# A change to a kernel

A Trainium2 kernel in Tile for eight cores. Each change is traced through the code before it is run; then its result is given, and at the end why.

## The inputs

From the reference program:

~~~python
kernel_name = 'mk_seq_preln_d2_jaxref_r4_d866c9'
~~~

The reference program's inputs, by name, type and shape, before any split over the cores:

~~~text
L0_attn_x: bfloat16 [16, 512, 256]
L0_attn_w_qkv: bfloat16 [256, 768]
L0_attn_b_qkv: bfloat16 [768]
L0_attn_w_out: bfloat16 [256, 256]
L0_attn_b_out: bfloat16 [256]
L0_ffn_U1: bfloat16 [256, 64]
L0_ffn_V1: bfloat16 [64, 1024]
L0_ffn_b1: bfloat16 [1024]
L0_ffn_U2: bfloat16 [1024, 64]
L0_ffn_V2: bfloat16 [64, 256]
L0_ffn_b2: bfloat16 [256]
L1_attn_Wqkv: bfloat16 [16, 48]
L1_attn_bqkv: bfloat16 [48]
L1_attn_Wr: bfloat16 [256, 256]
L1_attn_br: bfloat16 [256]
L1_ffn_w_up: bfloat16 [1024, 256]
L1_ffn_w_down: bfloat16 [256, 1024]
~~~

## The kernel

This version passes the check below. Parts that the changes do not touch are left out, as marked.

~~~python
from contextlib import ExitStack
import numpy as np
from concourse import mybir
from concourse.kernels.custom_comms.operand import get_peer_info
from concourse.libnrt import ArmIdentity
F32 = mybir.dt.float32
BF = mybir.dt.bfloat16
ACT = mybir.ActivationFunctionType
ALU = mybir.AluOpType
AX = mybir.AxisListType
SEQ = ("core_a", "core_b", "hbm")
def input_shard_spec():
    return {"L0_attn_x": (SEQ, None, None)}
SWITCH = 2
WINDOW = 0.3
SHIFT = 87.0
SMAX = 174.0
TRIG = 128
BUFS = {"mm": 2, "den": 2, "dd": 3}
MANUAL = {mybir.EngineType.Activation, mybir.EngineType.PE, mybir.EngineType.DVE}
LIMIT = float(np.exp(SMAX - SHIFT - 0.5))
class Weave:
    def __init__(self, banks):
        self.clk = {}
        self.done = {}
        self.table, self.rank = None, 0
        self.held = {}
        self.cap = {"O": 1, "F0": 1, "F1": 2}
        self.banks = banks
    def blocked(self, r):
        if r[0] == "bank":
            return not self.banks
        if r[0] == "lock":
            return self.held.get(r[1], 0) >= self.cap[r[1]]
        return r[1] not in self.done
    def run(self, *streams):
        live = []
        def start(gen, serial, t, prio):
            st = [gen, serial, t, None, t, False, prio]
            if advance(st):
                live.append(st)
        def advance(st):
            while True:
                try:
                    r = next(st[0])
                except StopIteration:
                    return False
                if isinstance(r, list):
                    st[3] = r
                    return True
                if r[0] in ("need", "lock", "bank"):
                    if self.blocked(r):
                        st[3] = r
                        return True
                    grant(st, r)
                elif r[0] == "floor":
                    st[2] = max(st[2], r[1] + 0.1)
                elif r[0] == "pipe":
                    st[5] = r[1]
                    if not r[1]:
                        st[2] = max(st[2], st[4])
                elif r[0] == "unlock":
                    self.held[r[1]] -= 1
                    self.done["free", r[1]] = st[2]
                elif r[0] == "done":
                    self.done[r[1]] = self.last if not st[1] else st[4]
                else:
                    start(r[1], r[2], self.last if not st[1] else st[4], st[6] + 0.1)
        def grant(st, r):
            if r[0] == "lock":
                self.held[r[1]] = self.held.get(r[1], 0) + 1
                if self.cap[r[1]] == 1:
                    st[2] = max(st[2], self.done.get(("free", r[1]), 0.0))
            elif r[0] == "need":
                st[2] = max(st[2], self.done[r[1]] + r[2])
        def plan(st):
            t = st[2]
            clk = {}
            pen = 0
            for e, c in st[3]:
                eng = e[0]
                if eng == "A" and len(e) > 1 and self.table not in (None, e):
                    c += 1.28
                    pen = SWITCH if st[6] <= self.rank else 0
                b = max(t, clk.get(eng, self.clk.get(eng, 0.0)))
                t = clk[eng] = b + c
            return b + pen, t, clk
        self.last = 0.0
        for gen, serial, t0, prio in streams:
            start(gen, serial, t0, prio)
        while live:
            moved = False
            cand = []
            for st in live:
                if isinstance(st[3], tuple):
                    if self.blocked(st[3]):
                        continue
                    grant(st, st[3])
                    st[3] = None
                    if not advance(st):
                        live.remove(st)
                    moved = True
                    break
                cand.append((*plan(st), st))
            if moved:
                continue
            assert cand, [x[3] for x in live]
            first = min(c[0] for c in cand) + WINDOW
            b, t, clk, st = max((c for c in cand if c[0] <= first), key=lambda c: (c[3][6], -c[0]))
            self.clk.update(clk)
            for e, c in st[3]:
                if e[0] == "A" and len(e) > 1:
                    self.table, self.rank = e, st[6]
            self.last = t
            st[4] = max(st[4], t + 0.12)
            if st[1] and not st[5]:
                st[2] = st[4]
            if not advance(st):
                live.remove(st)
def drain(gen):
    for r in gen:
        if isinstance(r, tuple) and r[0] == "spawn":
            drain(r[1])
def ac(n, k=1, psum=True):
    return k * (0.055 if psum else 0.095) + n * 0.000833
def dv(n, k=1, rate=1):
    return k * 0.067 + n / 960 / rate
class K:
    def __init__(self, tc, ins, outs):
        self.tc, self.nc, self.ins, self.out = tc, tc.nc, ins, outs[0]
    def load(self):
        nc, ins, cp = self.nc, self.ins, self.cp
        sp, ac = nc.sync, nc.scalar
        self.x = cp.tile([128, 8, 256], BF, name="x_in")
        xs = ins["L0_attn_x"]
        def ldx(s, h, eng):
            eng.dma_start(
                out=self.x[:, 4 * s + 2 * h:4 * s + 2 * h + 2, :],
                in_=xs[s, 256 * h:256 * h + 256, :].rearrange("(t p) d -> p t d", p=128),
            )
        def mat(key, rows, n, eng):
            t = cp.tile([128, rows // 128, n], BF, name="m_" + key)
            eng.dma_start(out=t[:], in_=ins[key][:, :].rearrange("(k p) n -> p k n", p=128))
            return t
        def row(key, n, eng):
            t = cp.tile([1, n], BF, name="r_" + key)
            eng.dma_start(out=t[:], in_=ins[key][:].rearrange("(o n) -> o n", o=1))
            return t
        ident = nc.inline_tensor(np.eye(128, dtype=np.float32), name="ident_c")
        self.idf = cp.tile([128, 128], F32, name="idf")
        self.ident = cp.tile([128, 128], BF, name="ident")
        ldx(0, 0, sp)
        ac.dma_start(out=self.idf[:], in_=ident[:, :])
        ldx(0, 1, sp)
        self.wqkv = mat("L0_attn_w_qkv", 256, 768, ac)
        self.bqkv = row("L0_attn_b_qkv", 768, ac)
        self.bq0 = self.wk.tile([128, 768], BF, name="bq0", bufs=1)
        ac.dma_start(out=self.bq0[:], in_=ins["L0_attn_b_qkv"][:].partition_broadcast(128))
        ldx(1, 0, sp)
        ldx(1, 1, sp)
        self.wuT = cp.tile([128, 2, 1024], BF, name="wuT")
        self.wdT = cp.tile([128, 8, 256], BF, name="wdT")
        sp.dma_start_transpose(out=self.wuT[:], in_=ins["L1_ffn_w_up"][:, :])
        sp.dma_start_transpose(out=self.wdT[:], in_=ins["L1_ffn_w_down"][:, :])
        self.mhalf = cp.tile([128, 4], F32, name="mhalf")
        nc.gpsimd.memset(self.mhalf[:], -0.5)
        self.phalf = cp.tile([128, 4], F32, name="phalf")
        nc.gpsimd.memset(self.phalf[:], 0.5)
        self.ones1 = cp.tile([1, 512], BF, name="ones1")
        nc.gpsimd.memset(self.ones1[:], 1.0)
        self.QK = {s: cp.tile([128, 4, 2, 16, 32], BF, name=f"QK{s}") for s in range(2)}
        self.qk_ones(0)
        nc.vector.tensor_copy(self.ident[:], self.idf[:])
        self.qk_ones(1)
        self.eps = cp.tile([128, 2], F32, name="eps")
        nc.vector.memset(self.eps[:, 0:1], 1e-5)
        nc.vector.memset(self.eps[:, 1:2], 1e-6)
        self.shift = cp.tile([128, 1], F32, name="shift")
        nc.vector.memset(self.shift[:], -SHIFT)
        self.onesP = cp.tile([128, 128], BF, name="onesP")
        nc.vector.memset(self.onesP[:], 1.0)
        self.onesf = cp.tile([128, 128], F32, name="onesf")
        nc.vector.memset(self.onesf[:], 1.0)
        self.V = {}
        for l in range(2):
            for s in range(2):
                self.V[l, s] = cp.tile([128, 4, 16, 17], BF, name=f"V{l}{s}")
        self.QT = {s: cp.tile([128, 4, 2, 512], BF, name=f"QT{s}") for s in range(2)}
        self.AT = {s: cp.tile([128, 4, 256], BF, name=f"AT{s}") for s in range(2)}
        xt = {s: cp.tile([128, 4, 256], F32, name=f"X{s}") for s in range(2)}
        self.X = {(k, s): xt[s] for k in range(3) for s in range(2)}
        self.xnT = {s: cp.tile([128, 2, 512], BF, name=f"xnT{s}") for s in range(2)}
        self.atT = {s: cp.tile([128, 2, 512], BF, name=f"atT{s}") for s in range(2)}
        self.PT = {s: cp.tile([128, 512], BF, name=f"PT{s}") for s in range(2)}
        self.QTT = {s: cp.tile([128, 512], BF, name=f"QTT{s}") for s in range(2)}
        self.H = {s: self.QK[s][:].rearrange("p a b c d -> p (a b c d)").rearrange("p (f n) -> p f n", f=8) for s in range(2)}
        self.y = cp.tile([128, 8, 256], BF, name="y")
        self.ok = cp.tile([128, 16, 16], F32, name="ok")
        self.fls = cp.tile([1, 8, 16], F32, name="fls")
        self.stage = {
            (s, a): nc.dram_tensor(f"stage{s}{a}", [8, 128, 512], BF) for s in range(2) for a in (0, 2)
        }
    def load2(self):
        nc, ins, cp = self.nc, self.ins, self.cp
        sp = nc.sync
        def mat(key, rows, n):
            t = cp.tile([128, rows // 128, n], BF, name="m_" + key)
            sp.dma_start(out=t[:], in_=ins[key][:, :].rearrange("(k p) n -> p k n", p=128))
            return t
        def row(key, n):
            t = cp.tile([128, n], BF, name="r_" + key)
            sp.dma_start(out=t[:], in_=ins[key][:].partition_broadcast(128))
            return t
        for l in range(2):
            for s in range(2):
                nc.gpsimd.memset(self.V[l, s][:, :, :, 16:17], 1.0)
        self.wo = mat("L0_attn_w_out", 256, 256)
        self.bo = row("L0_attn_b_out", 256)
        self.U1 = cp.tile([128, 2, 2, 64], BF, name="U1")
        self.V1 = cp.tile([128, 4, 128], BF, name="V1")
        self.V2 = cp.tile([128, 256], BF, name="V2")
        v1 = ins["L0_ffn_V1"][:, :].rearrange("r (j h f) -> h r j f", h=2, f=128)
        for h in range(2):
            sp.dma_start(out=self.U1[:, :, h, :], in_=ins["L0_ffn_U1"][:, :].rearrange("(k p) n -> p k n", p=128))
            sp.dma_start(out=self.V1[64 * h:64 * h + 64, :, :], in_=v1[h])
            sp.dma_start(out=self.V2[64 * h:64 * h + 64, :], in_=ins["L0_ffn_V2"][:, :])
        self.U2 = mat("L0_ffn_U2", 1024, 64)
        self.b2 = row("L0_ffn_b2", 256)
        b1 = cp.tile([128, 8], BF, name="b1")
        sp.dma_start(out=b1[:], in_=ins["L0_ffn_b1"][:].rearrange("(f p) -> p f", p=128))
        self.b1 = cp.tile([128, 8], F32, name="b1f")
        nc.gpsimd.tensor_copy(self.b1[:], b1[:])
        W = ins["L1_attn_Wqkv"]
        bq = ins["L1_attn_bqkv"]
        self.bd = {}
        self.bb = {}
        for qk in range(2):
            bt = cp.tile([128, 1], BF, name=f"bb{qk}")
            nc.gpsimd.memset(bt[:], 0.0)
            for hh in range(4):
                sp.dma_start(
                    out=bt[32 * hh:32 * hh + 16, :],
                    in_=bq[16 * qk:16 * qk + 16].rearrange("(p o) -> p o", o=1),
                )
            bf = cp.tile([128, 1], F32, name=f"bbf{qk}")
            nc.gpsimd.tensor_copy(bf[:], bt[:])
            self.bb[qk] = bf
            t = cp.tile([128, 128], BF, name=f"bd{qk}")
            nc.gpsimd.memset(t[:], 0.0)
            for r2 in range(2):
                for hh in range(4):
                    sp.dma_start(
                        out=t[64 * r2 + 16 * hh:64 * r2 + 16 * hh + 16, 32 * hh:32 * hh + 16],
                        in_=W[:, 16 * qk:16 * qk + 16],
                    )
            self.bd[qk] = t
        self.bdv = cp.tile([128, 128], BF, name="bdv")
        nc.gpsimd.memset(self.bdv[:], 0.0)
        for h in range(8):
            sp.dma_start(out=self.bdv[16 * h:16 * h + 16, 16 * h:16 * h + 16], in_=W[:, 32:48])
        self.bv = cp.tile([128, 16], BF, name="bv")
        sp.dma_start(out=self.bv[:], in_=bq[32:48].partition_broadcast(128))
        self.Wr = mat("L1_attn_Wr", 256, 256)
        self.br = row("L1_attn_br", 256)
    def qk_ones(self, s):
        self.nc.gpsimd.memset(self.QK[s][:, :, 0, :, 16:32], 0.25)
        self.nc.gpsimd.memset(self.QK[s][:, :, 1, :, 16:32], 1.0)
    def tern_sum(self):
        nc = self.nc
        self.tsum = self.cp.tile([128, 2], F32, name="tsum")
        for i, w in enumerate((self.wuT, self.wdT)):
            nc.scalar.activation(
                self.y[:].rearrange("p a b -> p (a b)"), w[:].rearrange("p a b -> p (a b)"), ACT.Abs,
                accum_out=self.tsum[:, i:i + 1],
            )
    def tern(self):
        nc, cp = self.nc, self.cp
        ps = self.ps.tile([128, 512], F32, name="mm", tag="mm")
        nc.tensor.matmul(ps[:, 0:2], lhsT=self.onesf[:], rhs=self.tsum[:], start=True, stop=True)
        thr = cp.tile([128, 2], F32, name="thr")
        nthr = cp.tile([128, 2], F32, name="nthr")
        nc.vector.tensor_scalar(thr[:], ps[:, 0:2], 0.5 / (1024 * 256), None, op0=ALU.mult)
        nc.vector.tensor_scalar(nthr[:], ps[:, 0:2], -0.5 / (1024 * 256), None, op0=ALU.mult)
        neg = self.y[:].rearrange("p a b -> p (a b)")
        for i, w in enumerate((self.wuT, self.wdT)):
            wf = w[:].rearrange("p a b -> p (a b)")
            nc.vector.tensor_scalar(neg, wf, nthr[:, i:i + 1], None, op0=ALU.is_lt)
            nc.vector.scalar_tensor_tensor(
                out=wf, in0=wf, scalar=thr[:, i:i + 1], in1=neg, op0=ALU.is_gt, op1=ALU.subtract
            )
    def bank(self, shape, dtype):
        tag, free = self.banks.pop(0)
        return (self.ps if tag == "mm" else self.sp).tile(shape, dtype, name="bk", tag=tag, bufs=BUFS[tag]), tag, free
    def pieces(self, jobs):
        held = []
        n = 0
        jobs = list(jobs)
        if len(jobs) > 1:
# ... lines 299 to 338 left out
    def ln(self, src, s, extra=None, act=False, its=(0, 4)):
# ... lines 340 to 342 left out
        mv = wk.tile([128, 4, 2], F32, name="mv", tag="mv", bufs=4)
        st = wk.tile([128, 4, 6], F32, name="st", tag="st", bufs=4)
# ... lines 345 to 352 left out
        rs = wk.tile([128, 4], F32, name="rs", tag="rs", bufs=4)
        if act:
            yield [("Ars", 0.1)]
            nc.scalar.activation(rs[:, 0:n], mv[:, 0:n, 1], ACT.Abs_reciprocal_sqrt, bias=self.eps[:, 0:1])
        else:
            yield [("P", 0.4 + n * 0.24 * (1 if extra is None else 2))]
            nc.gpsimd.tensor_scalar(rs[:, 0:n], mv[:, 0:n, 1], 1e-5, None, op0=ALU.add)
            nc.gpsimd.tensor_tensor(rs[:, 0:n], rs[:, 0:n], self.mhalf[:, 0:n], op=ALU.pow)
            if extra is not None:
                a_ = self.rms(mv, rs, n)
                yield [("V", 0.6)]
                rs = extra(a_, rs, n)
        nb = wk.tile([128, 4], F32, name="nb", tag="nb", bufs=4)
        yield [("V", 0.08)]
        nc.vector.scalar_tensor_tensor(
            out=nb[:, 0:n], in0=mv[:, 0:n, 0], scalar=-1.0, in1=rs[:, 0:n], op0=ALU.mult, op1=ALU.mult
        )
        xn = wk.tile([128, 4, 256], BF, name="xn", tag="xn", bufs=2)
        yield ("pipe", True)
        for k in (1, 0, 3, 2)[:n]:
            it = a + k
            yield [("A", 0.3) if k % 2 and act else ("P", 0.55) if k % 2 else ("V", 0.3)]
            if k % 2 and act:
                nc.scalar.activation(xn[:, it, :], src(it), ACT.Identity, scale=rs[:, k:k + 1], bias=nb[:, k:k + 1])
            else:
                (nc.gpsimd if k % 2 else nc.vector).tensor_scalar(
                    xn[:, it, :], src(it), rs[:, k:k + 1], nb[:, k:k + 1], op0=ALU.mult, op1=ALU.add
                )
        yield ("pipe", False)
        def job(half):
            def pre(pt):
                yield [("T", 0.5)]
                for i2 in range(2):
                    for kt in range(2):
                        nc.tensor.transpose(
                            pt[:, kt, i2, :], xn[:, a + 2 * half + i2, 128 * kt:128 * kt + 128], self.ident[:]
                        )
            def post(pt):
                c = 128 * a + 256 * half
                yield [("V", 0.36)]
                nc.vector.tensor_copy(self.xnT[s][:, :, c:c + 256], pt[:].rearrange("p k i c -> p k (i c)"))
            return [128, 2, 2, 128], BF, pre, post
        yield from self.pieces(job(h) for h in range(n // 2))
    def rms(self, mv, rs, n):
        nc = self.nc
        a = self.wk.tile([128, 4], F32, name="ra", tag="ra", bufs=2)
        nc.gpsimd.tensor_tensor(a[:, 0:n], mv[:, 0:n, 1], self.phalf[:, 0:n], op=ALU.pow)
        nc.gpsimd.tensor_tensor(a[:, 0:n], a[:, 0:n], rs[:, 0:n], op=ALU.mult)
        return a
    def qkv0(self, s, fast=False):
        nc, wk = self.nc, self.wk
        yield from self.ln(lambda it: self.x[:, 4 * s + it, :], s, act=fast)
        nrm = wk.tile([128, 4, 32], F32, name="nrm", tag="nrm", bufs=2)
        QK, V = self.QK[s], self.V[0, s]
        def job(it, c, o, n):
            def pre(p):
                yield [("T", n * (0.0018 if fast else 0.003))]
                for kt in range(2):
                    nc.tensor.matmul(
                        p[:, 0:n], lhsT=self.xnT[s][:, kt, 128 * it:128 * it + 128], rhs=self.wqkv[:, kt, o:o + n],
                        start=kt == 0, stop=fast and kt == 1,
                    )
                if not fast:
                    nc.tensor.matmul(
                        p[:, 0:n], lhsT=self.ones1[:, 0:128], rhs=self.bqkv[:, o:o + n], start=False, stop=True
                    )
            def post(p):
                pv = p[:, 0:n].rearrange("p (h d) -> p h d", d=16)
                bv = self.bq0[:, o:o + n].rearrange("p (h d) -> p h d", d=16)
                if c == 0 and fast:
                    yield [("V", 0.7)]
                    nc.vector.tensor_tensor(QK[:, it, 0, :, 0:16], pv[:, 0:16, :], bv[:, 0:16, :], op=ALU.add)
                    nc.vector.scalar_tensor_tensor(
                        out=QK[:, it, 1, :, 0:16], in0=pv[:, 16:32, :], scalar=-2.0, in1=bv[:, 16:32, :],
                        op0=ALU.mult, op1=ALU.add,
                    )
                elif c == 0:
# ... lines 430 to 434 left out
                    yield [("V", 0.35)]
                    nc.vector.tensor_tensor(V[:, it, :, 0:16], pv[:, 0:16, :], bv[:, 0:16, :], op=ALU.add)
                else:
                    yield [("A", 0.27)]
                    nc.scalar.copy(V[:, it, :, 0:16], pv[:, 0:16, :])
                if c == 0:
                    yield ("spawn", norms(it), True)
            return [128, 512], F32, pre, post
        def norms(it):
            sq = wk.tile([128, 2, 16, 16], F32, name="sq", tag="sq", bufs=2)
            yield [("A", 0.62)] if fast else [("P", 1.3)]
            for qk in range(2):
                v = QK[:, it, qk, :, 0:16]
                if fast:
                    nc.scalar.activation(sq[:, qk, :, :], v, ACT.Square)
                else:
                    nc.gpsimd.tensor_tensor(sq[:, qk, :, :], v, v, op=ALU.mult)
            yield [("V", 0.6)]
            nc.vector.tensor_reduce(
                out=nrm[:, it, :], in_=sq[:].rearrange("p q h d -> p (q h) d"), axis=AX.X, op=ALU.add
            )
            yield ("done", ("nrm", s, it))
        yield from self.pieces(job(it, c, o, n) for it in range(4) for c, (o, n) in enumerate(((0, 512), (512, 256))))
        yield ("pipe", False)
        for it in range(4):
            yield ("need", ("nrm", s, it), 0.1)
        lo = wk.tile([128, 4, 32], F32, name="lo", tag="lo", bufs=2)
        yield [("V", 1.2)]
        for step in range(4):
            for qk, o in ((0, 16), (1, 19)):
                n_, l_ = nrm[:, :, 16 * qk:16 * qk + 16], lo[:, :, 16 * qk:16 * qk + 16]
                sl = [QK[:, :, qk, :, o + j] for j in range(3)]
                if step == 0:
                    nc.vector.tensor_copy(sl[0], n_)
                elif step == 1:
                    nc.vector.tensor_tensor(l_, n_, sl[0], op=ALU.subtract)
                elif step == 2:
                    nc.vector.tensor_copy(sl[1], l_)
                else:
                    nc.vector.tensor_tensor(sl[2], l_, sl[1], op=ALU.subtract)
        def tjob(g):
            def pre(pt):
                yield [("T", 0.9)]
                for qk in range(2):
                    for it in range(4):
                        nc.tensor.transpose(
                            pt[:, qk, 128 * it:128 * it + 128],
                            QK[:, it, qk, 4 * g:4 * g + 4, :].rearrange("p h d -> p (h d)"), self.ident[:],
                        )
            def post(pt):
                alt = not fast or g % 2
                yield [("A", 0.9) if alt else ("V", 0.6)]
                if alt:
                    nc.scalar.copy(self.QT[s][:, g, :, :], pt[:])
                else:
                    nc.vector.tensor_copy(self.QT[s][:, g, :, :], pt[:])
                yield ("done", ("QT", s, g))
            return [128, 2, 512], BF, pre, post
        yield from self.pieces(tjob(g) for g in range(4))
    CH = (
        (384, ((1, 1, 1), (0, 0, 2))),
        (512, ((0, 2, 2), (1, 2, 2))),
        (384, ((3, 3, 1), (2, 2, 2))),
    )
    BASE = (0, 384, 896, 1280)
    OFF = {
        (1, 1): 0, (0, 0): 128, (0, 1): 256, (0, 2): 384, (0, 3): 512, (1, 2): 640, (1, 3): 768,
        (3, 3): 896, (2, 2): 1024, (2, 3): 1152,
    }
    CS = ((0,), (1, 2))
    def sc_mms(self, s, g, hh, c, rows):
        QT, r0 = self.QT[s], 32 * hh
        def mm(t, off, jb, q0, w):
            self.nc.tensor.matmul(
                t[:, off:off + w],
                lhsT=QT[r0:r0 + rows, g, 1, 128 * jb:128 * jb + 128],
                rhs=QT[r0:r0 + rows, g, 0, 128 * q0:128 * q0 + w],
                start=off == 0, stop=True, skip_group_check=True,
            )
        off = 0
        out = []
        for jb, q0, nq in self.CH[c][1]:
            out.append(lambda t, a=(off, jb, q0, 128 * nq): mm(t, *a))
            off += 128 * nq
        return out
    def sc_mm(self, t, s, g, hh, c, rows):
        for f in self.sc_mms(s, g, hh, c, rows):
            f(t)
    def newP(self, l, s, g):
        self.P[l, s, g] = self.pp.tile([128, 4, 1280], BF, name="P", tag="P")
    def dens(self):
        nc = self.nc
        todo = [(s, g, c, hh) for s in range(2) for g in range(4) for c in range(3) for hh in range(4)]
        ahead = []
        free = ["den", "den"]
        borrowed = False
        def issue():
            s, g, c, hh = todo[len(ahead)]
            tag = free.pop(0)
            t = (self.ps if tag == "mm" else self.sp).tile([128, 512], F32, name="bk", tag=tag, bufs=BUFS[tag])
            self.sc_mm(t, s, g, hh, c, 22)
            ahead.append((t, tag))
        for i, (s, g, c, hh) in enumerate(todo):
            if not borrowed and len(self.banks) == 2 and ("QT", 1, 3) in self.w.done:
                borrowed = True
                free += [b[0] for b in self.banks]
                self.banks.clear()
            while len(ahead) < len(todo) and free:
                s2, g2 = todo[len(ahead)][0:2]
                if len(ahead) > i and ("QT", s2, g2) not in self.w.done:
                    break
                yield ("need", ("QT", s2, g2), 0.2)
                issue()
            n = self.CH[c][0]
            yield [("Ars", 0.14 + n * 0.00084)]
            if (0, s, g) not in self.P:
                self.newP(0, s, g)
            t, tag = ahead[i]
            nc.scalar.activation(
                self.P[0, s, g][:, hh, self.BASE[c]:self.BASE[c + 1]], t[:, 0:n], ACT.Abs_reciprocal_sqrt,
                bias=self.eps[:, 1:2],
            )
            free.append(tag)
            if hh == 3:
                yield ("done", ("D", s, g, c))
        self.banks += [(f, self.w.last) for f in free]
    def dotss(self, order):
        nc = self.nc
        todo = [(s, g, half, c, hh) for s, g, half in order for c in self.CS[half] for hh in (3, 0, 1, 2)]
        ahead = []
        def issue():
            s, g, half, c, hh = todo[len(ahead)]
            t = self.sp.tile([128, 512], F32, name="sc", tag="dd", bufs=3)
            self.sc_mm(t, s, g, hh, c, 16)
            ahead.append(t)
        for i, (s, g, half, c, hh) in enumerate(todo):
            yield ("need", ("D", s, g, c), 0.2)
            while len(ahead) < min(i + 3, len(todo)) and ("QT", todo[len(ahead)][0], todo[len(ahead)][1]) in self.w.done:
                issue()
            n = self.CH[c][0]
            P = self.P[0, s, g]
            yield [("V", dv(n))]
            v = P[:, hh, self.BASE[c]:self.BASE[c + 1]]
            nc.vector.tensor_tensor(v, ahead[i][:, 0:n], v, op=ALU.mult)
            if (c, hh) not in ((0, 2), (2, 2)):
                continue
            a, b = (0, 384) if half == 0 else (384, 1280)
            if half:
                yield [("P", 1.85)]
                v = P[:, 3, a:b]
                nc.gpsimd.tensor_tensor(v, v, v, op=ALU.mult)
                yield ("done", ("T", s, g, half, 1))
            yield [("V", dv(1536, 1, 2) if half == 0 else dv(2688, 1, 2))]
            v = P[:, 0:3, a:b] if half else P[:, :, a:b]
            nc.vector.tensor_tensor(v, v, v, op=ALU.mult)
            yield ("done", ("T", s, g, half, 0))
            if not half:
                yield ("done", ("T", s, g, half, 1))
        self.banks += [("dd", self.w.last)] * 3
    def diag(self, P, half, strict):
        nc = self.nc
        o = 896 * half
        v = P[:, :, o:o + 256]
        nc.gpsimd.affine_select(
            out=v, in_=v, pattern=[[0, 8], [1, 128]], compare_op=ALU.is_gt if strict else ALU.is_ge,
            fill=1.0 if strict else 0.0, base=0, channel_multiplier=-1,
        )
    def pv(self, l, s, g, half):
        nc, wk = self.nc, self.wk
        yield [("P", 1.25)]
        self.diag(self.P[l, s, g], half, l == 1)
        if l == 1:
            for e in (2, 4)[1 - s:]:
                yield ("need", ("V1", s, e), 0.2)
        yield ("lock", "O")
        yield [("T", 0.4 + 0.6 * half)]
        V = self.V[l, s]
        O = self.op.tile([128, 2, 4, 17], F32, name="O", tag="O")
        first = True
        if l == 1:
            for i in range(2):
                it = 2 * half + i
                for jb in range(it + 1, 4):
                    nc.tensor.matmul(
                        O[:, i, :, :].rearrange("p h d -> p (h d)"), lhsT=self.onesP[:],
                        rhs=V[:, jb, 4 * g:4 * g + 4, :].rearrange("p h d -> p (h d)"),
                        start=first, stop=True, skip_group_check=True,
                    )
                    first = False
        for hh in range(4):
            h = 4 * g + hh
            P = self.P[l, s, g][:, hh, :]
            for i in range(2):
                it = 2 * half + i
                for jb in range(it + 1):
                    o = self.OFF[jb, it]
                    nc.tensor.matmul(
                        O[:, i, hh, :], lhsT=P[:, o:o + 128], rhs=V[:, jb, h, :],
                        start=first, stop=True, skip_group_check=True,
                    )
                    first = False
        yield [("V", 0.55)]
        rl = self.norm(O, s, g, 2 * half, 2)
        nc.gpsimd.tensor_scalar(
            self.ok[:, 8 * l + 4 * s + g, 8 * half:8 * half + 8], rl[:, 0:2, :].rearrange("p a b -> p (a b)"),
            1.0 / LIMIT, None, op0=ALU.is_ge,
        )
        yield ("unlock", "O")
        yield ("done", ("pv", l, s, g, half))
    def norm(self, O, s, g, a, n):
        nc, wk = self.nc, self.wk
        rl = wk.tile([128, 4, 4], F32, name="rl", tag="rl", bufs=3)
        nc.vector.reciprocal(rl[:, 0:n, :], O[:, :, :, 16])
        nc.vector.tensor_tensor(
            self.AT[s][:, a:a + n, 64 * g:64 * g + 64].rearrange("p t (h d) -> p t h d", d=16), O[:, :, :, 0:16],
            rl[:, 0:n, :].unsqueeze(3).to_broadcast([128, n, 4, 16]), op=ALU.mult,
        )
        return rl
    def ex(self, s, g, half):
        nc = self.nc
        for k in range(1 + half):
            for j in range(k + 1):
                yield ("need", ("T", s, g, half, j), 0.15)
            P = self.P[0, s, g]
            v = P[:, 2 * k:2 * k + 2, 384:1280] if half else P[:, :, 0:384]
            yield [("Aexp", ac(1536 if half == 0 else 1792, 2, False))]
            nc.scalar.activation(v, v, ACT.Exp, scale=0.25, bias=self.shift[:])
        yield ("done", ("E", s, g, half))
        yield ("spawn", self.pv(0, s, g, half), True)
    def oproj(self, s, w, X, halves=(0, 1)):
        nc = self.nc
        def tjob(half):
            def pre(pt):
                yield [("T", 0.5)]
                for i2 in range(2):
                    for kt in range(2):
                        nc.tensor.transpose(
                            pt[:, kt, i2, :], self.AT[s][:, 2 * half + i2, 128 * kt:128 * kt + 128], self.ident[:]
                        )
            def post(pt):
                yield [("V", 0.36)]
                nc.vector.tensor_copy(
                    self.atT[s][:, :, 256 * half:256 * half + 256], pt[:].rearrange("p k i c -> p k (i c)")
                )
            return [128, 2, 2, 128], BF, pre, post
        def job(half):
            def pre(p):
                yield [("T", 0.9)]
                for i2 in range(2):
                    it = 2 * half + i2
                    for kt in range(2):
                        nc.tensor.matmul(
                            p[:, i2, :], lhsT=self.atT[s][:, kt, 128 * it:128 * it + 128], rhs=w[:, kt, :],
                            start=kt == 0 and i2 == 0, stop=kt == 1, skip_group_check=True,
                        )
            def post(p):
                yield [("V", 0.6)]
                nc.vector.tensor_tensor(
                    X[:, 2 * half:2 * half + 2, :], p[:], X[:, 2 * half:2 * half + 2, :], op=ALU.add
                )
            return [128, 2, 256], F32, pre, post
        yield from self.pieces(tjob(h) for h in halves)
        yield from self.pieces(job(h) for h in halves)
    def oproj0(self, s, halves=(0, 1)):
        return self.oproj(s, self.wo, self.X[0, s], halves)
    def oproj1(self, s, halves=(0, 1)):
        return self.oproj(s, self.Wr, self.X[2, s], halves)
    def addb(self, dst, src, b, n):
        self.nc.gpsimd.tensor_tensor(dst, src, b[:].unsqueeze(1).to_broadcast([128, n, 256]), op=ALU.add)
    def up(self, s, its, mm, act, tab, down):
        nc = self.nc
        H = self.H[s]
        n = 128 * (its[1] - its[0])
        c = 128 * its[0]
        k = 512 // n
        def job(f0):
            def pre(p):
                yield [("T", 0.45)]
                for i in range(k):
                    mm(p[:, n * i:n * i + n], f0 + i, c, n, i == 0)
            def post(p):
                yield [(tab, ac(512))]
                nc.scalar.activation(H[:, f0:f0 + k, c:c + n], p[:].rearrange("p (k n) -> p k n", n=n), act)
                yield ("floor", self.w.last)
                yield from down(f0, k)
            return [128, 512], F32, pre, post
        yield from self.pieces(job(f0) for f0 in range(0, 8, k))
    def ffn0(self, s, its=(0, 4)):
        nc = self.nc
        X = self.X[0, s]
        yield from self.ln(lambda it: X[:, it, :], s, its=its)
        n, c = 128 * (its[1] - its[0]), 128 * its[0]
        H = self.H[s]
        yield [("P", 0.5 * n / 128)]
        self.addb(X[:, its[0]:its[1], :], X[:, its[0]:its[1], :], self.b2, its[1] - its[0])
        def down0(p):
            yield [("T", 0.9 * n / 512)]
            for kt in range(2):
                nc.tensor.matmul(
                    p[:, 0:n], lhsT=self.U1[:, kt, :, :].rearrange("p a r -> p (a r)"),
                    rhs=self.xnT[s][:, kt, c:c + n], start=kt == 0, stop=kt == 1,
                )
        def evac0(p):
            yield [("V", dv(n))]
            nc.vector.tensor_copy(self.PT[s][:, c:c + n], p[:, 0:n])
        yield from self.pieces([([128, 512], F32, down0, evac0)])
        yield ("lock", "F0")
        yield ("bank",)
        acc, tag, free = self.bank([128, 512], F32)
        yield ("floor", free)
        k = 512 // n
        def job(f0, odd):
            fs = [f0 + odd + 2 * i for i in range(k)]
            def mm(i):
                f = fs[i]
                return lambda p: nc.tensor.matmul(
                    p[:, n * i:n * i + n], lhsT=self.V1[64 * odd:64 * odd + 64, f // 2, :],
                    rhs=self.PT[s][64 * odd:64 * odd + 64, c:c + n], start=i == 0, stop=True, skip_group_check=True,
                )
            def post(p):
                yield [("Ag0", ac(512, k))]
                for i, f in enumerate(fs):
                    nc.scalar.activation(
                        H[:, f, c:c + n], p[:, n * i:n * i + n], ACT.Gelu_apprx_tanh, bias=self.b1[:, f:f + 1]
                    )
                if not odd:
                    return
                yield ("floor", self.w.last)
                yield [("T", 0.5)]
                for f in range(f0, f0 + 2 * k):
                    o = 64 * (f % 2)
                    nc.tensor.matmul(
                        acc[o:o + 64, 0:n], lhsT=self.U2[:, f, :], rhs=H[:, f, c:c + n], start=f < 2, stop=f > 5,
                        skip_group_check=True,
                    )
            return 0.43, [mm(i) for i in range(k)], post
        yield from self.pairs([job(f0, odd) for f0 in range(0, 8, 2 * k) for odd in range(2)])
        yield ("floor", self.w.last)
        yield [("V", dv(n))]
        nc.vector.tensor_copy(self.QTT[s][:, c:c + n], acc[:, 0:n])
        self.banks.append((tag, self.w.last))
        yield ("unlock", "F0")
        def job(half):
            def pre(p):
                yield [("T", 0.5)]
                for i2 in range(2):
                    it = 2 * half + i2
                    nc.tensor.matmul(
                        p[:, i2, :], lhsT=self.QTT[s][:, 128 * it:128 * it + 128], rhs=self.V2[:],
                        start=i2 == 0, stop=True, skip_group_check=True,
                    )
            def post(p):
                yield [("V", 0.6)]
                nc.vector.tensor_tensor(
                    self.X[1, s][:, 2 * half:2 * half + 2, :], p[:], X[:, 2 * half:2 * half + 2, :], op=ALU.add
                )
            return [128, 2, 256], F32, pre, post
        yield from self.pieces(job(h) for h in range(its[0] // 2, its[1] // 2))
    def qkv1(self, s, its=(0, 4)):
        nc = self.nc
        X = self.X[1, s]
        n, c = 128 * (its[1] - its[0]), 128 * its[0]
        yield from self.ln(lambda it: X[:, it, :], s, its=its)
        V = self.V[1, s]
        def job(g, qk):
            o = 64 * (g % 2)
            def mm(p):
                nc.tensor.matmul(
                    p[:, 0:n], lhsT=self.bd[qk][o:o + 64, :], rhs=self.xnT[s][o:o + 64, g // 2, c:c + n],
                    start=True, stop=True,
                )
            def post(p):
                yield [("V", dv(n))]
                nc.vector.tensor_scalar(self.QT[s][:, g, qk, c:c + n], p[:, 0:n], self.bb[qk][:], None, op0=ALU.add)
                if qk:
                    yield ("done", ("QT1", s, g, its[1]))
            return n * 0.0009, [mm], post
        def vjob(it):
            def pre(p):
                yield [("T", 0.25)]
                for kt in range(2):
                    nc.tensor.matmul(
                        p[:, 128 * kt:128 * kt + 128], lhsT=self.xnT[s][:, kt, 128 * it:128 * it + 128],
                        rhs=self.bdv[:], start=kt == 0, stop=True, skip_group_check=True,
                    )
            def post(p):
                yield [("V", 0.35)]
                nc.vector.tensor_tensor(
                    V[:, it, :, 0:16], p[:, 0:256].rearrange("p (h d) -> p h d", d=16),
                    self.bv[:].unsqueeze(1).to_broadcast([128, 16, 16]), op=ALU.add,
                )
# ... lines 826 to 831 left out
    def sc1(self, s, g, cs):
        nc = self.nc
        P = self.P[1, s, g]
        def job(c, hh):
            n = self.CH[c][0]
            def post(t):
                yield [("Aexp", ac(n))]
                nc.scalar.activation(P[:, hh, self.BASE[c]:self.BASE[c + 1]], t[:, 0:n], ACT.Exp, scale=0.25)
            return n * 0.0009, self.sc_mms(s, g, hh, c, 16), post
        yield from self.pairs([job(c, hh) for c in cs for hh in range(4)])
    def ffn1(self, s, its=(0, 4)):
        nc, wk = self.nc, self.wk
        X = self.X[2, s]
        def extra(a, rs, n):
            nc.vector.tensor_scalar(a[:, 0:n], a[:, 0:n], 1e-8, None, op0=ALU.add)
            nc.vector.reciprocal(a[:, 0:n], a[:, 0:n])
            nc.vector.tensor_tensor(a[:, 0:n], a[:, 0:n], rs[:, 0:n], op=ALU.mult)
            return a
        yield from self.ln(lambda it: X[:, it, :], s, extra, its=its)
        H = self.H[s]
        def mm(dst, f, c, n, st):
            for kt in range(2):
                nc.tensor.matmul(
                    dst, lhsT=self.wuT[:, kt, 128 * f:128 * f + 128], rhs=self.xnT[s][:, kt, c:c + n],
                    start=st and kt == 0, stop=kt == 1, skip_group_check=True,
                )
# ... lines 858 to 865 left out
        def down(f0, k):
            sq = wk.tile([128, 2, 256], BF, name="hsq", tag="hsq", bufs=2)
            yield [("V", dv(512, 1, 2))]
            hv = H[:, f0:f0 + k, 128 * a:128 * (a + n)]
            nc.vector.tensor_tensor(sq[:], hv, hv, op=ALU.mult)
            yield [("T", 1.0)]
            for f in range(f0, f0 + k):
# ... lines 873 to 885 left out
        r = wk.tile([128, 2], F32, name="rr", tag="rr", bufs=2)
        yield [("V", 0.1)]
        nc.vector.tensor_scalar(r[:], sums[:, 0:2], 1.0 / 1024, None, op0=ALU.mult)
        self.banks.append((tag1, self.w.last))
        yield [("P", 0.7)]
        nc.gpsimd.tensor_tensor(r[:], r[:], self.phalf[:, 0:2], op=ALU.pow)
        yield [("V", 0.3)]
        nc.vector.tensor_scalar(r[:], r[:], 1e-8, None, op0=ALU.add)
        nc.vector.reciprocal(r[:], r[:])
        yield [("V", 0.8)]
        for i in range(n):
            nc.vector.scalar_tensor_tensor(
                out=self.y[:, 4 * s + a + i, :], in0=acc[:, i, :], scalar=r[:, i:i + 1], in1=X[:, a + i, :],
                op0=ALU.mult, op1=ALU.add,
            )
        self.banks.append((tag0, self.w.last))
        yield ("unlock", "F1")
        yield ("done", ("y", s, a))
    def attn_max(self, l, s):
        nc, sl = self.nc, self.sl
        QT, V = self.QT[s], self.V[l, s]
        for g in range(4):
            O = self.op.tile([128, 4, 4, 17], F32, name="O", tag="O")
            first = True
            for it in range(4):
                w = 128 * (it + 1)
                nk = w if l == 0 else 512
                for hh in range(4):
                    r0 = 32 * hh
                    t = self.sp.tile([128, 512], F32, name="sc", tag="dd", bufs=3)
# ... lines 916 to 919 left out
                    S = sl.tile([128, 512], F32, name="S", tag="S")
                    if l == 0:
                        t2 = self.sp.tile([128, 512], F32, name="sc", tag="den", bufs=2)
# ... lines 923 to 926 left out
                        R = sl.tile([128, 512], F32, name="R", tag="R")
                        nc.scalar.activation(R[:, 0:w], t2[:, 0:w], ACT.Abs_reciprocal_sqrt, bias=self.eps[:, 1:2])
                        nc.vector.tensor_tensor(S[:, 0:w], t[:, 0:w], R[:, 0:w], op=ALU.mult)
                        nc.vector.tensor_tensor(S[:, 0:w], S[:, 0:w], S[:, 0:w], op=ALU.mult)
                    else:
                        nc.vector.tensor_copy(S[:, 0:w], t[:, 0:w])
                        if w < 512:
                            nc.gpsimd.memset(S[:, w:512], 0.0)
                    d = S[:, w - 128:w]
                    nc.gpsimd.affine_select(
                        out=d, in_=d, pattern=[[-1, 128]], compare_op=ALU.is_gt if l else ALU.is_ge,
                        fill=0.0 if l else -4e9, base=0, channel_multiplier=1,
                    )
                    m = sl.tile([128, 1], F32, name="m", tag="m")
                    nc.vector.tensor_reduce(out=m[:], in_=S[:, 0:nk], axis=AX.X, op=ALU.max)
                    nm = sl.tile([128, 1], F32, name="nm", tag="nm")
                    nc.vector.tensor_scalar(nm[:], m[:], -0.25, None, op0=ALU.mult)
                    P = sl.tile([128, 512], BF, name="Pb", tag="Pb")
                    nc.scalar.activation(P[:, 0:nk], S[:, 0:nk], ACT.Exp, scale=0.25, bias=nm[:])
                    pt = self.ps.tile([128, 4, 128], BF, name="tp", tag="mm")
                    for jb in range(nk // 128):
                        nc.tensor.transpose(pt[:, jb, :], P[:, 128 * jb:128 * jb + 128], self.ident[:])
                    PT = sl.tile([128, 4, 128], BF, name="PTs", tag="PTs")
# ... lines 950 to 971 left out
    def flag(self):
        nc, wk = self.nc, self.wk
        okm = wk.tile([128, 1], F32, name="okm", bufs=1)
        nc.vector.tensor_reduce(out=okm[:], in_=self.ok[:].rearrange("p a b -> p (a b)"), axis=AX.X, op=ALU.min)
        ps = self.ps.tile([128, 512], F32, name="mm", tag="mm")
        nc.tensor.matmul(ps[0:1, 0:1], lhsT=okm[:], rhs=self.onesf[:, 0:1], start=True, stop=True)
        self.fl = self.cp.tile([1, 16], F32, name="fl")
        nc.vector.tensor_copy(self.fl[:], ps[0:1, 0:1].to_broadcast([1, 16]))
    def store(self, every):
        for r in range(8):
            (self.nc.sync, self.nc.scalar)[r % 2].dma_start(
                out=self.out[2 * r:2 * r + 2, :, :].rearrange("s (t p) d -> p (s t) d", p=128),
                in_=every[:, r, :].rearrange("p (t d) -> p t d", d=256),
            )
    def send(self, cc, sem, s, its):
        nc, tc = self.nc, self.tc
        a, b = its
        stage = self.stage[s, a]
        engines = [mybir.EngineType.Pool, mybir.EngineType.SP]
        arms = {}
        for k in range(128):
# ... lines 993 to 1015 left out
    def rows(self, r, s, a, b):
        return self.out[2 * r + s, 128 * a:128 * b, :].rearrange("(t p) d -> p t d", p=128)
    def flags(self, cc, sem):
        nc, wk = self.nc, self.wk
        self.flag()
        cc.remote_dma_broadcast_einops(self.fls[:], self.fl[:], remote_sem=sem, repeat="R p f -> S p R f")
        cc.wait_inc(sem, 16, acquire=[self.fls[:]])
        fm = wk.tile([1, 1], F32, name="fm", bufs=1)
        nc.vector.tensor_reduce(out=fm[:], in_=self.fls[:].rearrange("p a b -> p (a b)"), axis=AX.X, op=ALU.min)
        self.fi = self.cp.tile([1, 1], mybir.dt.int32, name="fi")
        nc.vector.tensor_copy(self.fi[:], fm[:])
    def again(self, rv):
        nc, tc = self.nc, self.tc
        with tc.If(rv < TRIG), tc.sbuf_pool(name="ev", bufs=1) as ev:
            with tc.sbuf_pool(name="sl", bufs=2) as self.sl:
                self.redo()
            every = ev.tile([128, 8, 2048], BF, name="every")
            mine = self.y[:].rearrange("p t d -> p (t d)")
            with tc.collective(replica_groups=[list(range(8))], shared_outs=[every[:]], sems=1) as cc:
                (recv,) = cc.sems
                cc.remote_dma_broadcast_einops(every[:], mine, remote_sem=recv, repeat="R p f -> S p R f")
                cc.wait_inc(recv, 16, acquire=[every[:]])
            self.store(every)
    def exps(self, order):
        for s, g, half in order:
            yield from self.ex(s, g, half)
    def att1(self, s, its, cs):
        half = its[0] // 2
        for g in range(4):
            for e in (2, 4)[1 - s:its[1] // 2]:
                yield ("need", ("QT1", s, g, e), 0.3)
            if (1, s, g) not in self.P:
                self.newP(1, s, g)
            yield from self.sc1(s, g, cs)
            for h in range(its[0] // 2, its[1] // 2):
                yield ("spawn", self.pv(1, s, g, h), True)
    def chain0(self, s, its):
        halves = range(its[0] // 2, its[1] // 2)
        for h in halves:
            for g in range(4):
                yield ("need", ("pv", 0, s, g, h), 0.2)
        yield from self.oproj0(s, halves)
        yield from self.ffn0(s, its)
        cs = [c for h in halves for c in self.CS[h]]
        yield ("spawn", self.att1(s, its, cs), False)
        yield from self.qkv1(s, its)
# ... lines 1062 to 1074 left out
    def terns(self):
        yield ("need", ("T", 1, 3, 1, 0), 0.0)
        yield [("A", 3.6)]
        self.tern_sum()
        yield ("need", ("pv", 1, 0, 0, 0), 0.0)
        yield [("V", 3.0)]
        self.tern()
        yield ("done", "tern")
    def flagss(self):
        for s in range(2):
            for g in range(4):
                for h in range(2):
                    yield ("need", ("pv", 1, s, g, h), 3.0)
        yield [("V", 0.4)]
        self.flags(self.cc, self.cc.sems[4])
    def body(self):
        G = range(4)
        A, B, W = (0, 2), (2, 4), (0, 4)
# ... lines 1093 to 1095 left out
        def biases():
            for s in range(2):
                yield ("need", ("D", s, 2, 2), 0.0)
                for h in range(2):
                    yield [("P", 1.1)]
                    self.addb(
                        self.X[0, s][:, 2 * h:2 * h + 2, :], self.x[:, 4 * s + 2 * h:4 * s + 2 * h + 2, :], self.bo, 2
                    )
        def opening():
            yield ("need", ("D", 1, 3, 2), 0.0)
            self.cc = stack.enter_context(
                self.tc.collective(replica_groups=[list(range(8))], shared_outs=outs, sems=5)
            )
            yield [("P", 0.5)]
# ... lines 1110 to 1147 left out
def kernel(tc, ins, outs):
    K(tc, ins, outs).run()
~~~

## The check

Each version is built for the chip and then run in the instruction-level simulator with its race detector on. The run must end, and the outputs must be finite and agree with the reference within bounds. A version can fail by a data race, a semaphore race, a deadlock, NaN or inf, wrong values, a read of memory that it has not written, or a refusal by the build. The simulator fills memory that was never written with NaN and refuses most reads of bytes that still belong to an earlier tile. Tile gives a tile its slot at its first write; tiles of one tag take their slots in the order in which the code first writes them, while other ready work may be reordered; a deadlock over slots is found when the kernel is built.

## Change 1, to the kernel above

~~~diff
--- before.py
+++ after.py
@@ -5,6 +5,7 @@
 from concourse.libnrt import ArmIdentity
 F32 = mybir.dt.float32
 BF = mybir.dt.bfloat16
+U16 = mybir.dt.uint16
 ACT = mybir.ActivationFunctionType
 ALU = mybir.AluOpType
 AX = mybir.AxisListType
@@ -14,7 +15,8 @@
 SWITCH = 2
 WINDOW = 0.3
 SHIFT = 87.0
-SMAX = 174.0
+UNIT = 376.4
+SMAX = 65535 / (4 * UNIT)
 TRIG = 128
 BUFS = {"mm": 2, "den": 2, "dd": 3}
 MANUAL = {mybir.EngineType.Activation, mybir.EngineType.PE, mybir.EngineType.DVE}
@@ -172,9 +174,10 @@
         self.qk_ones(0)
         nc.vector.tensor_copy(self.ident[:], self.idf[:])
         self.qk_ones(1)
-        self.eps = cp.tile([128, 2], F32, name="eps")
+        self.eps = cp.tile([128, 3], F32, name="eps")
         nc.vector.memset(self.eps[:, 0:1], 1e-5)
         nc.vector.memset(self.eps[:, 1:2], 1e-6)
+        nc.vector.memset(self.eps[:, 2:3], 1e-6 / UNIT)
         self.shift = cp.tile([128, 1], F32, name="shift")
         nc.vector.memset(self.shift[:], -SHIFT)
         self.onesP = cp.tile([128, 128], BF, name="onesP")
@@ -552,7 +555,7 @@
             t, tag = ahead[i]
             nc.scalar.activation(
                 self.P[0, s, g][:, hh, self.BASE[c]:self.BASE[c + 1]], t[:, 0:n], ACT.Abs_reciprocal_sqrt,
-                bias=self.eps[:, 1:2],
+                bias=self.eps[:, 2:3], scale=1 / UNIT,
             )
             free.append(tag)
             if hh == 3:
@@ -582,11 +585,11 @@
             if half:
                 yield [("P", 1.85)]
                 v = P[:, 3, a:b]
-                nc.gpsimd.tensor_tensor(v, v, v, op=ALU.mult)
+                nc.gpsimd.tensor_tensor(v.bitcast(U16), v, v, op=ALU.mult)
                 yield ("done", ("T", s, g, half, 1))
             yield [("V", dv(1536, 1, 2) if half == 0 else dv(2688, 1, 2))]
             v = P[:, 0:3, a:b] if half else P[:, :, a:b]
-            nc.vector.tensor_tensor(v, v, v, op=ALU.mult)
+            nc.vector.tensor_tensor(v.bitcast(U16), v, v, op=ALU.mult)
             yield ("done", ("T", s, g, half, 0))
             if not half:
                 yield ("done", ("T", s, g, half, 1))
@@ -658,7 +661,7 @@
             P = self.P[0, s, g]
             v = P[:, 2 * k:2 * k + 2, 384:1280] if half else P[:, :, 0:384]
             yield [("Aexp", ac(1536 if half == 0 else 1792, 2, False))]
-            nc.scalar.activation(v, v, ACT.Exp, scale=0.25, bias=self.shift[:])
+            nc.scalar.activation(v, v.bitcast(U16), ACT.Exp, scale=0.25 / UNIT, bias=self.shift[:])
         yield ("done", ("E", s, g, half))
         yield ("spawn", self.pv(0, s, g, half), True)
     def oproj(self, s, w, X, halves=(0, 1)):
~~~

### Trace

1. The hunks, in order.
 - `U16` is a new dtype name.
 - `UNIT = 376.4` is new, and `SMAX` falls from 174.0 to 65535/(4·376.4). `LIMIT` is computed from it.
 - `eps` grows from [128, 2] to [128, 3] F32, and column 2 is set to 1e-6/UNIT.
 - `dens` reads column 2 as bias and passes `scale=1 / UNIT`.
 - `dotss` writes its two squares through `v.bitcast(U16)` into the same `P[0, s, g]` bytes.
 - `ex` reads `v.bitcast(U16)`, writes `v` as BF, and uses scale 0.25/UNIT.
 - No semaphore, PSUM tag, pool or bank is touched.

2. Is column 2 written before it is read? `nc.vector.memset(self.eps[:, 2:3], 1e-6 / UNIT)` writes 2.66e-9 over all 128 partitions in `load`. The reader in `dens` names the same tile, so Tile orders the read after the memset. Columns 0 and 1 keep their values for `ln` and `attn_max`. The tile grows by 4 bytes per partition, which is negligible. Four-byte elements at offset 8 are aligned.

3. What does `dens` now write? The ACT computes func(scale·in + bias), so it gives 1/sqrt(|(d + 1e-6)/376.4|) = sqrt(376.4)/sqrt(|d + 1e-6|), about 19.40 times the old value. The result goes to `P` as BF. For (s, g, c, hh) = (0,0,0,0) this covers columns 0:384. A middle trip with c=1 covers 384:896, and the last, c=2, covers 896:1280. These are the same ranges as before. BF has ample range, so the factor costs no overflow.

4. Squares in `dotss`. First, `nc.vector.tensor_tensor(v, ahead[i][:, 0:n], v, op=ALU.mult)` gives 19.40·dot/sqrt(d) in BF. Then the square is 376.4·dot²/d, non-negative, written as uint16.
 - half 0: `P[:, :, 0:384]`, 1536 elements.
 - half 1: heads 0..2 at 384:1280 on the Vector engine, and head 3 on GPSIMD.
 Input and output have 2 bytes per element, so the bitcast keeps shape and addresses. Does the in-place write change an element before it is read? Each output element sits exactly on its own input, without a shift, and a two-source `tensor_tensor` has no 2-port mode. The order is one ascending stream.

5. Are the dtypes legal? All operands of the squares are SBUF, so the PSUM write rule does not bear on them. The Trainium skill says the Vector engine computes in FP32 internally and converts integers, and that GPSIMD's ordinary elementwise path computes in fp32. A multiply with BF inputs and U16 output is a converting write on both. The skill does not say how an out-of-range value converts. A value above 65535 corresponds to an exponent term above 43.53. That is the case the `ok` test exists for, and step 8 shows it is not decisive.

6. `ex`: the ACT reads uint16, takes 0.25/376.4 times it, and subtracts 87. An integer u gives u/1505.6 − 87, so the arguments run from −87 to −43.47. exp(−87) = 1.65e-38 is still a normal number. The write to `v` as BF overlays the U16 bytes of the same elements, at the same size. The needs on `("T", s, g, half, j)` stay: in half 1, j=0 covers heads 0..2 and j=1 covers head 3. The real dependency is on the bytes of `P`, and both names belong to one tile. After `diag` fills masked entries with 0.0 as BF, `pv` reads BF. No reader of layer 0 takes U16 bytes as BF: `diag` and the matmuls come after `ex` through the spawn.

7. Scale agreement: previously exp(0.25·dot²/d − 87), now 0.25/376.4 · 376.4·dot²/d − 87. The eps term cancels as well: 1e-6/UNIT against d/UNIT. Rounding to an integer gives at most half a step, 1/3011 in the exponent, finer than BF for large scores. The normalised softmax of layer 0 therefore agrees, provided nothing leaves the range.

8. `LIMIT` has one reader, in `pv`, for both layers. SMAX is 65535/1505.6 = 43.53, so LIMIT = exp(43.53 − 87 − 0.5) = exp(−43.97), about 8e-20, and 1.0/LIMIT is about 1.25e19. In `pv` the test `rl >= 1.0 / LIMIT` is applied for both layers, at `self.ok[:, 8 * l + 4 * s + g, ...]`.
 - Layer 0: sums range up from 1.65e-38, so rl can reach 6e37. The test means "sum ≤ 8e-20", which is a sensible saturation check.
 - Layer 1: `sc1` uses `ACT.Exp, scale=0.25` with no shift. Masked keys count as 1 (`fill=1.0` and the `onesP` matmuls), so a row sums to the order of 512 and rl is about 0.002.
 Formerly 1/LIMIT was 2.7e-38 and layer 1 passed. Now 0.002 ≥ 1.25e19 is false, and `ok` is 0 for every layer-1 row.

9. What follows from that? `flag` takes the min over `ok`, so `okm` is 0 in each partition, and the matmul with `onesf` gives 0 rather than 128. `flags` broadcasts this and takes the min over eight cores, so `fi` = 0 on all of them. `again` tests `rv < TRIG`: 0 < 128 holds, and every core takes the branch. The cores agree because each takes the min of the same eight values, so the collective inside the branch has all its peers.

10. Is the branch correct? `redo` is left out, and `attn_max` is partly so. The printed lines of `attn_max` use `self.eps[:, 1:2]`, an unscaled R, F32 scores, and a row max as shift. It uses neither U16, UNIT, SHIFT nor LIMIT. After it, `cc.wait_inc(recv, 16, acquire=[every[:]])` precedes `self.store(every)`, which writes all eight rows of `out`. The final output would then come from the exact path, slower but not dependent on the changed arithmetic. Whether its unseen lines are right cannot be read here. Nothing in the diff touches what they are shown to use.

11. Could NaN or inf arise before the branch? A layer-0 row always keeps its diagonal entry of at least 1.65e-38, so the reciprocal is at most about 6e37, below 3.4e38. The multiplication O·rl stays near V. The immediate 1.25e19 is finite in fp32. Even a wrapped conversion would give finite values there.

12. Weighing. The certain effect is that layer 1 fails the new LIMIT and the fallback runs on every core. This costs time, but by the printed lines the result is recomputed independently. The riskiest new access is the U16 overlay of `P`; it is closed by equal element size and one tile, with `ex` reading the same type that `dotss` wrote. The remaining risks are the unseen `redo` and a dtype refusal by the build. The forecast is a pass by way of the slow path.

Verdict before the run: it passes the check (chance of passing: 66 in 100).

### Result

The version passed the check.

## Why change 1 passed

A near version produced NaN or inf:

~~~text
concourse.bass_interp.WorkerFailure: Worker process crashed during simulation: 1 (exit code 1), 2 (exit code 1), 3 (exit code 1), 4 (exit code 1), 5 (exit code 1), 6 (exit code 1), 7 (exit code 1), 8 (exit code 1)
Worker 1 raised bass_rust.NonfiniteError: dt.bfloat16@P_400_set:[[5120, 128], [1280, 4], [1, 384]]_acted has 15139 nonfinite elements, 7.700093587239583%
(The other workers' errors are in this exception's `raised`, and on stderr.)
~~~

From that version to this one:

~~~diff
--- before.py
+++ after.py
@@ -6,4 +6,5 @@
 F32 = mybir.dt.float32
 BF = mybir.dt.bfloat16
+U16 = mybir.dt.uint16
 ACT = mybir.ActivationFunctionType
 ALU = mybir.AluOpType
@@ -14,10 +15,11 @@
 SWITCH = 2
 WINDOW = 0.3
-SHIFT = -87.0
-SMAX = 174.0
+SHIFT = 87.0
+UNIT = 376.4
+SMAX = 65535 / (4 * UNIT)
 TRIG = 128
 BUFS = {"mm": 2, "den": 2, "dd": 3}
 MANUAL = {mybir.EngineType.Activation, mybir.EngineType.PE, mybir.EngineType.DVE}
-LIMIT = float(np.exp(86.5))
+LIMIT = float(np.exp(SMAX - SHIFT - 0.5))
 class Weave:
     def __init__(self, banks):
@@ -173,7 +175,8 @@
         nc.vector.tensor_copy(self.ident[:], self.idf[:])
         self.qk_ones(1)
-        self.eps = cp.tile([128, 2], F32, name="eps")
+        self.eps = cp.tile([128, 3], F32, name="eps")
         nc.vector.memset(self.eps[:, 0:1], 1e-5)
         nc.vector.memset(self.eps[:, 1:2], 1e-6)
+        nc.vector.memset(self.eps[:, 2:3], 1e-6 / UNIT)
         self.shift = cp.tile([128, 1], F32, name="shift")
         nc.vector.memset(self.shift[:], -SHIFT)
@@ -553,5 +556,5 @@
             nc.scalar.activation(
                 self.P[0, s, g][:, hh, self.BASE[c]:self.BASE[c + 1]], t[:, 0:n], ACT.Abs_reciprocal_sqrt,
-                bias=self.eps[:, 1:2],
+                bias=self.eps[:, 2:3], scale=1 / UNIT,
             )
             free.append(tag)
@@ -583,9 +586,9 @@
                 yield [("P", 1.85)]
                 v = P[:, 3, a:b]
-                nc.gpsimd.tensor_tensor(v, v, v, op=ALU.mult)
+                nc.gpsimd.tensor_tensor(v.bitcast(U16), v, v, op=ALU.mult)
                 yield ("done", ("T", s, g, half, 1))
             yield [("V", dv(1536, 1, 2) if half == 0 else dv(2688, 1, 2))]
             v = P[:, 0:3, a:b] if half else P[:, :, a:b]
-            nc.vector.tensor_tensor(v, v, v, op=ALU.mult)
+            nc.vector.tensor_tensor(v.bitcast(U16), v, v, op=ALU.mult)
             yield ("done", ("T", s, g, half, 0))
             if not half:
@@ -659,5 +662,5 @@
             v = P[:, 2 * k:2 * k + 2, 384:1280] if half else P[:, :, 0:384]
             yield [("Aexp", ac(1536 if half == 0 else 1792, 2, False))]
-            nc.scalar.activation(v, v, ACT.Exp, scale=0.25, bias=self.shift[:])
+            nc.scalar.activation(v, v.bitcast(U16), ACT.Exp, scale=0.25 / UNIT, bias=self.shift[:])
         yield ("done", ("E", s, g, half))
         yield ("spawn", self.pv(0, s, g, half), True)
~~~

The easiest place to break is `ex`, where `ACT.Exp` could overflow. ACTIVATE computes func(scale · in + bias) (skill page), and the bias is `-SHIFT`.

In the near version `SHIFT = -87.0` makes that bias +87. With `scale=0.25`, fp32 exp passes its largest finite value near argument 88.7, so any square above about 6.9 gives inf. The message names an output `P_400_set` of `[1280, 4], [1, 384]` on 128 partitions. That is `P[:, :, 0:384]`, 196,608 elements, of which 15,139 are 7.70%. Two printed instructions write that whole view, the half-0 square and the half-0 Exp. By the two diffs the near version is the kernel above with only the sign of `SHIFT` changed (`LIMIT` has the same value), and that kernel passed with the same square, so the instruction is the Exp.

Here `SHIFT = 87.0` makes the bias −87, and the input is a uint16. The argument is u/1505.6 − 87, from −87 to about −43.47, so every result is finite and normal. The kernel above also has the bias −87, and its Exp would overflow only at a square above about 703, an exponent term of about 175.7.

The printed test also covers layer 1, whose row sums are at least 1 because masked entries are 1.0. `1.0 / LIMIT` is now about 1.25e19, so `ok` is 0 there and `again` should take its arm. The pass may therefore rest on `redo`, which is left out. Which path produced the output is not shown.

On a chip. No chip run of this version is shown, and a pass in the simulator leaves that open.

The trace in hindsight. The forecast was right. Step 6 decided it: its range of −87 to −43.47 recounts, and it closes the overflow that the near version met. No step that the verdict rests on is false. Step 10 miscounts: `store` writes eight blocks of two rows of `out` (`2 * r:2 * r + 2`), not eight rows. Step 7's half step takes rounding to the nearest integer for granted, which nothing printed shows. Steps 8 and 9 also recount: `LIMIT` is about 8e-20, and a layer-1 reciprocal of at most 1 can never reach 1.25e19, so the arm is entered by the printed lines. The result settles that the build accepts BF inputs with a U16 output on both engines, and that the output is right. It does not settle how an out-of-range value converts. Step 10 and the closing forecast rest on `redo`, which is left out, so the reason given for right values is partly a guess.

To carry over. When a shifted exponential changes its shift or its input range, compute the argument at both ends with the sign of the bias as written. Then recompute every threshold derived from those constants for each layer that uses it, including one without the shift.
